# A change to a kernel

A Trainium2 kernel in Tile. Each change is traced through the code before it is run; then its result is given, and at the end why.

## The inputs

From the reference program:

~~~python
kernel_name = 'mk_xattn_ffn_d1_seqx_r4_a0ad05'
~~~

The reference program's inputs, by name, type and shape:

~~~text
x: float32 [4, 1024, 256]
ctx_1024: float32 [4, 77, 256]
L0_xattn_Wq: float32 [256, 256]
L0_xattn_Wkv: float32 [256, 512]
L0_xattn_Wout: float32 [256, 256]
L0_xattn_bout: float32 [256]
L0_ffn_w_fc: float32 [1024, 256]
L0_ffn_b_fc: float32 [1024]
L0_ffn_w_proj: float32 [256, 1024]
L0_ffn_b_proj: float32 [256]
~~~

## The kernel

This version passes the check below. Lines that stand in the diff are not repeated here, as marked.

~~~python
from collections import deque
from contextlib import ExitStack
import concourse.bass as bass
import concourse.tile as tile
from concourse import mybir
from concourse._compat import with_exitstack
from concourse.masks import make_identity
F32 = mybir.dt.float32
BF16 = mybir.dt.bfloat16
I32 = mybir.dt.int32
AF = mybir.ActivationFunctionType
ALU = mybir.AluOpType
AX = mybir.AxisListType
PSUM = bass.MemoryType.PSUM
P = 128
HEADS = 16
HD = 16
PAD = 32
HPC = P // HD
MXR = 1
HPG = 4
NG = HEADS // HPG
ICW = 512
EPS = 1e-5
NEG = -1e30
QBLK = 32
MBITS = 3
def merge(*lists):
    items = []
    for n, units in enumerate(lists):
        for i, u in enumerate(units):
            items.append(((i + 0.5) / len(units), n, u))
    items.sort(key=lambda t: t[:2])
    return [u for _, _, u in items]
@with_exitstack
def kernel_body(
    ctx: ExitStack,
    tc: tile.TileContext,
    x: bass.AP,
    mem: bass.AP,
    wq: bass.AP,
    wkv: bass.AP,
    wout: bass.AP,
    bout: bass.AP,
    w_fc: bass.AP,
    b_fc: bass.AP,
    w_proj: bass.AP,
    b_proj: bass.AP,
    out: bass.AP,
):
    nc = tc.nc
    B, N, D = x.shape
    M = mem.shape[1]
    HID = w_fc.shape[0]
    NT = N // P
    TT = B * NT
    KC = D // P
    HC = HID // P
    scale = HD ** -0.5
    xf = x.flatten_outer_dims()
    of = out.flatten_outer_dims()
    const = ctx.enter_context(tc.tile_pool(name="const", bufs=1))
# ... lines 63 to 87 stand in the diff
    tri = const.tile([P, ICW], F32, name="tri")
    nc.gpsimd.memset(tri, 0.0)
    nc.gpsimd.affine_select(
        out=tri[:, ZW:], in_=tri[:, ZW:], compare_op=ALU.is_ge, fill=NEG, base=0,
        pattern=[[-1, P]], channel_multiplier=1,
    )
    ones3 = const.tile([3, P], BF16, name="ones3")
    nc.gpsimd.memset(ones3, 1.0)
    ident4 = ident.rearrange("p (c r) -> p c r", r=PAD)
    negrow = const.tile([P, 1], F32, name="negrow")
    nc.vector.tensor_reduce(negrow, ident4[:, :, MXR], axis=AX.X, op=ALU.add, negate=True)
    identb = const.tile([P, P], BF16, name="identb")
    nc.vector.tensor_copy(identb, ident)
    NBIAS = 2 * D + HID
    bias3 = const.tile([3, NBIAS], BF16, name="bias3")
    B_OUT, B_PROJ, B_FC = 0, D, 2 * D
    def bias_parts(tile_of, lo, srcs):
        n = sum(src.shape[0] for src in srcs)
        braw = tile_of(n)
        at = 0
        for src in srcs:
            nc.scalar.dma_start(
                out=braw[:, at : at + src.shape[0]], in_=src.partition_broadcast(3)
            )
            at += src.shape[0]
        bacc_ = tile_of(n)
        part = tile_of(n).bitcast(BF16)[:, 0:n]
        into = bias3[:, lo : lo + n]
        def emit():
            for r in range(3):
                nc.vector.tensor_copy(part, braw)
                if r == 0:
                    nc.vector.tensor_scalar(bacc_, part, ident[0:3, 0:1], None, ALU.mult)
                else:
                    nc.vector.scalar_tensor_tensor(
                        bacc_ if r < 2 else into, part, ident[0:3, r : r + 1], bacc_,
                        ALU.mult, ALU.add,
                    )
                if r < 2:
                    nc.vector.tensor_sub(braw, braw, part)
# ... lines 128 to 136 stand in the diff
        v = small.tile([P, n], F32, name="v")
        nc.vector.tensor_scalar(v, mv[:, t0:t1, 1], EPS, None, ALU.add)
        y = small.tile([P, n], F32, name="y")
        nc.vector.tensor_scalar(
            y.bitcast(I32), v.bitcast(I32), -0.5, float(0x5F3759DF), ALU.mult, ALU.add
        )
        e = small.tile([P, n], F32, name="e")
        for step in range(3):
            nc.vector.tensor_mul(e, y, y)
# ... lines 146 to 157 stand in the diff
        )
# ... lines 159 to 170 stand in the diff
    mv2 = const.tile([P, TT, 2], F32, name="mv2")
    rstd2 = const.tile([P, TT], F32, name="rstd2")
# ... lines 173 to 186 stand in the diff
        KEYS = M + N
        NJ = -(-KEYS // P)
        NIC = N // ICW
        VP, VOFF, SUMROW = 2 * HD + 3, (0, 3), (1, PAD - 1)
        vaugs = [keep.tile([P, NJ, HPC * VP], F32, name=f"vaug{i}") for i in range(2)]
# ... lines 192 to 199 stand in the diff
        for i in range(2):
            nc.gpsimd.memset(qTs[i], 0.0)
        for i in range(2):
            nc.scalar.copy(kTs[i], negrow.broadcast_to([P, KEYS]))
        def clear_units():
            units = [lambda: nc.gpsimd.memset(vaugs[0], 1.0)]
            for i in range(2, NQK):
                units.append(lambda i=i: nc.gpsimd.memset(qTs[i], 0.0))
                units.append(
                    lambda i=i: nc.gpsimd.tensor_copy(kTs[i], negrow.broadcast_to([P, KEYS]))
                )
            return units + [lambda: nc.gpsimd.memset(vaugs[1], 1.0)]
        junk = keep.tile([P, ICW], BF16, name="junk")
        def s_tile(shape, dtype=F32):
# ... lines 214 to 258 stand in the diff
                    nc.tensor.matmul(
                        vp[:nj, :], xT[b][:, k, jt * P : jt * P + nj], wv[:, k, :],
                        start=(k == 0), stop=(k == KC - 1),
                    )
                base = vaugs[b % 2][:nj, jt, :]
                nc.scalar.copy(
                    bass.AP(
                        base.tensor, base.offset,
                        [base.ap[0], [VP, HPC], [VOFF[1], 2], [2, HD]],
                    ),
                    vp[:nj, :].rearrange("p (q e d) -> p q e d", e=2, d=HD),
                )
            return emit
# ... lines 272 to 282 stand in the diff
                for k in range(KC):
                    nc.tensor.matmul(
                        pp[:, :n],
                        w[:, k, hi * P : (hi + 1) * P],
                        xT[b][:, k, first + lo : first + lo + n],
# ... lines 288 to 310 stand in the diff
            return [qk_unit(hh, "k", p) for p in range(-(-KEYS // ICW))]
        def q_units(hh):
            return [qk_unit(hh, "q", p) for p in range(NIC)] + [move_unit(hh, "q")]
        def max_pieces():
            pieces = []
            for it in range(NT):
                n = M + (it + 1) * P
                many = -(-n // ICW)
                step = -(-n // (2 * many)) * 2
                cuts = [min(i * step, n) for i in range(many + 1)]
                pieces += [(it, cuts[i], cuts[i + 1], i, many) for i in range(many)]
            return pieces
        mxs = {}
        def max_matmul(kk, piece, c, sp):
            it, lo, hi, _, _ = piece
            rows = slice(c * PAD, (c + 1) * PAD)
            nc.tensor.matmul(
                sp[:, 0 : hi - lo], qTs[kk % NQK][rows, it * P : (it + 1) * P],
                kTs[kk % NQK][rows, lo:hi],
                start=True, stop=True,
            )
        def max_reduce(kk, piece, c, sp):
            it, lo, hi, i, many = piece
            w = hi - lo
            if i == 0:
                before = -3.0e38
            else:
                before = mxs[kk, it, c][:, i - 1 : i]
            if i == many - 1:
                col = (it // 4 * HPG + c) * 4 + it % 4
                into = mxps[kk % 2][:, col : col + 1]
                mask = tri[:, ICW - w : ICW]
            else:
                if i == 0:
                    mxs[kk, it, c] = small.tile([P, 2], F32, name="mx", bufs=8)
                into = mxs[kk, it, c][:, i : i + 1]
                mask = tri[:, 0:w]
            if i == 0 and many > 1:
                nc.vector.tensor_reduce(into, sp[:, 0:w], axis=AX.X, op=ALU.max)
            else:
                nc.vector.tensor_tensor_reduce(
                    junk[:, 0:w], sp[:, 0:w], mask, 1.0, before, ALU.add, ALU.max, into
                )
        def put_max(kk, half):
            mt = small.tile([P, PAD], F32, name="mt")
            nc.vector.transpose(mt, mxps[kk % 2])
            NQ, NI = P // PAD, ICW // P
            md = dram.tile([NQ, 2, HPG, NI, PAD], F32, name="md")
            nc.sync.dma_start(out=md.rearrange("q f c i j -> (q f c i) j"), in_=mt)
            nc.sync.dma_start(
                out=qTs[kk % NQK][MXR:P:PAD, half * ICW : (half + 1) * ICW].rearrange(
                    "c (i q j) -> c i q j", q=NQ, j=PAD
                ),
                in_=md[:, half].rearrange("q c i j -> c i q j"),
            )
        def score_pieces():
            pieces = []
            for ic in range(NIC):
                for t in range(NJ):
                    i0 = max(0, t * P - M, ic * ICW)
                    if i0 < (ic + 1) * ICW:
                        pieces.append((t, ic, i0, (ic + 1) * ICW))
            return pieces
        PIECES = score_pieces()
        LAST = {ic: max(n for n, p in enumerate(PIECES) if p[1] == ic) for ic in range(NIC)}
        pts, av = {}, {}
        def score_matmul(kk, n, c, st, e):
            t, ic, i0, i1 = PIECES[n]
            nj = min(P, KEYS - t * P)
            rows = slice(c * PAD, (c + 1) * PAD)
            nc.tensor.matmul(
                st[:nj, e, : i1 - i0], kTs[kk % NQK][rows, t * P : t * P + nj],
                qTs[kk % NQK][rows, i0:i1],
                start=True, stop=True,
            )
        def score_exp(kk, n, pair, st):
            t, ic, i0, i1 = PIECES[n]
            nj = min(P, KEYS - t * P)
            w = i1 - i0
            pt = ptp.tile([P, 2, ICW], F32, name="pt")
            nc.scalar.activation(pt[:nj, :, :w], st[:nj, :, :w], AF.Exp, scale=scale)
            base = i0 - (t * P - M)
            behind = min(w, nj - 1 - base)
            if behind > 0:
                nc.gpsimd.affine_select(
                    out=pt[:nj, :, :behind], in_=pt[:nj, :, :behind], compare_op=ALU.is_ge,
                    fill=0.0, base=base, pattern=[[0, 2], [1, behind]], channel_multiplier=-1,
                )
            pts[kk, n, pair] = pt
        def times_v(kk, n, part):
            b, g = divmod(kk, NG)
            t, ic, i0, i1 = PIECES[n]
            nj = min(P, KEYS - t * P)
            w = i1 - i0
            cut = w // 4 * 2 if w >= ICW // 2 else w
            lo, hi = (0, cut) if part == 0 else (cut, w)
            if t == 0 and part == 0:
                av[kk, ic] = ps_av.tile([P, ICW], F32, name="av_ps")
            acc = av[kk, ic]
            off = i0 - ic * ICW
            if lo < hi:
                for c in range(HPG):
                    v0 = (g * HPG + c) // 2 * VP + VOFF[c % 2]
                    nc.tensor.matmul(
                        acc[c * PAD : (c + 1) * PAD, off + lo : off + hi],
                        vaugs[b % 2][:nj, t, v0 : v0 + PAD],
                        pts[kk, n, c // 2][:nj, c % 2, lo:hi],
                        start=(t == 0 and part == 0),
                        stop=(n == LAST[ic]),
                        skip_group_check=True,
# ... lines 421 to 436 stand in the diff
            for e in range(2):
                nc.sync.dma_start(
# ... lines 439 to 507 stand in the diff
        ]
        w_units += [
            weight_unit(
                w_proj[r * P : (r + 1) * P, q * D : (q + 1) * D],
                wprT[:, q * KC : (q + 1) * KC, r * P : (r + 1) * P],
            )
            for r in range(D // P) for q in range(HID // D)
        ]
        MAXP = max_pieces()
        assert len(MAXP) == len(PIECES)
        STEPS = len(PIECES)
        HALF_AT = max(n for n, p in enumerate(MAXP) if p[0] < ICW // P)
        LAG = 2
        late = deque()
        LATER = 3
        clock = [0]
        pending = []
        carry = []
# ... lines 526 to 533 stand in the diff
            pending[:] = [p for p in pending if p[0] > clock[0]]
            for _, stage in sorted(due, key=lambda p: p[0]):
                stage()
        def first_step(n):
            st = ps_st.tile([P, 2, ICW], F32, name="st_ps")
            tops = [s_tile([P, ICW]), s_tile([P, ICW]), st[:, 0, :], st[:, 1, :]]
            for c, sp in enumerate(tops):
                max_matmul(0, MAXP[n], c, sp)
            for c, sp in enumerate(tops):
                max_reduce(0, MAXP[n], c, sp)
        def half_step(kk, n, pair):
            other = 1 - pair
            tops, st = [], None
            has_max, has_main = kk + 1 < B * NG, kk >= 0
            if has_main:
                st = ps_st.tile([P, 2, ICW], F32, name="st_ps")
            for e in range(2):
                if has_max:
                    tops.append(s_tile([P, ICW]))
                    max_matmul(kk + 1, MAXP[n], pair * 2 + e, tops[e])
                if has_main:
                    score_matmul(kk, n, other * 2 + e, st, e)
            for e, sp in enumerate(tops):
                max_reduce(kk + 1, MAXP[n], pair * 2 + e, sp)
            if has_main:
                score_exp(kk, n, other, st)
        def run(kk, extras):
# ... lines 561 to 569 stand in the diff
                        half_step(kk, n, pair)
                    elif pair == 0:
                        first_step(n)
                    if len(late) > LAG - 1:
                        k2, n2 = late[0]
                        times_v(k2, n2, pair)
                        if pair:
                            late.popleft()
                    if n == 1 and pair == 0 and kk >= 0:
                        put_max(kk, 1)
# ... lines 580 to 592 stand in the diff
        last = B * NG - 1
        pairs = B * NG // 2
        def bias_tile(n):
            return ptp.tile([P, 2, ICW], F32, name="pt").rearrange("p e n -> p (e n)")[0:3, 0:n]
# ... lines 597 to 703 stand in the diff
]
_OUTS = [((4, 1024, 256), "float32")]
def kernel(**inputs):
    import numpy as _np
    import concourse.bacc as _bacc
    import concourse.tile as _tile
    from concourse import mybir as _mybir
    from concourse.bass_utils import run_bass_kernel_spmd as _run
    nc = _bacc.Bacc("TRN2", target_bir_lowering=False, num_devices=1)
    arrays, args = {}, []
    for name in _INS:
        a = _np.ascontiguousarray(inputs[name])
        arrays[f"in_{name}_dram"] = a
        args.append(nc.dram_tensor(f"in_{name}_dram", a.shape, _mybir.dt.from_np(a.dtype), kind="ExternalInput").ap())
    for i, (shape, dtype) in enumerate(_OUTS):
        dt = _mybir.dt.from_np(_np.dtype(dtype))
        args.append(nc.dram_tensor(f"out_{i}_dram", shape, dt, kind="ExternalOutput").ap())
    with _tile.TileContext(nc) as tc:
        kernel_body(tc, *args)
    r = _run(nc, [arrays], core_ids=[0])
    got = tuple(r.results[0][f"out_{i}_dram"] for i in range(len(_OUTS)))
    return got[0]
~~~

## The check

Each version is built for the chip and then run in the instruction-level simulator with its race detector on. The run must end, and the outputs must be finite and agree with the reference within bounds. A version can fail by a data race, a semaphore race, a deadlock, NaN or inf, wrong values, a read of memory that it has not written, or a refusal by the build. The simulator fills memory that was never written with NaN and refuses most reads of bytes that still belong to an earlier tile. Tile gives a tile its slot at its first write; tiles of one tag take their slots in the order in which the code first writes them, while other ready work may be reordered; a deadlock over slots is found when the kernel is built. The race detector takes semaphore waits and drains, with what follows from them, as order. Queue order serves between TensorE's matmuls and transposes, except in the row-tile case below; on another engine it does not order a compute instruction's write after an earlier compute instruction's read, whatever the distance. It also counts as data races, when nothing orders them, two engines on one PSUM bank and 32-partition quadrant, reads included; two matmuls from different row tiles of one tiling mode into one bank and quadrant; and two Pool instructions in which different Q7 cores both read or both write the same 16 partitions, the cores being counted from each operand's start partition. A wait on an engine's compute instruction covers its earlier compute instructions. Most reads of SBUF or PSUM bytes last written under another tensor's name are refused, padding included.

## Change 1, to the kernel above

~~~diff
--- before.py
+++ after.py
@@ -63,25 +63,12 @@
     small = ctx.enter_context(tc.tile_pool(name="small", bufs=4))
     mode = ExitStack()
     mode.enter_context(tc.manual_schedule())
-    x_all = const.tile([P, TT, D], F32, name="x_all")
-    def load_x(t0, n):
-        nc.sync.dma_start(
-            out=x_all[:, t0 : t0 + n, :],
-            in_=xf[t0 * P : (t0 + n) * P, :].rearrange("(t p) d -> p t d", p=P),
-        )
-    for t0 in range(0, NT, 2):
-        load_x(t0, 2)
-    ctx_sb = const.tile([M, B, D], F32, name="ctx_sb")
-    nc.scalar.dma_start(out=ctx_sb, in_=mem.rearrange("b m d -> m b d"))
     wq_sb = const.tile([P, KC, D], F32, name="wq_sb")
     wk_sb = const.tile([P, KC, D], F32, name="wk_sb")
     wv = const.tile([P, KC, D], F32, name="wv")
     wo_sb = const.tile([P, KC, D], F32, name="wo_sb")
     for w, src in ((wk_sb, wkv[:, 0:D]), (wq_sb, wq), (wv, wkv[:, D : 2 * D]), (wo_sb, wout)):
         nc.scalar.dma_start(out=w, in_=src.rearrange("(k p) n -> p k n", p=P))
-    for b in range(1, B):
-        for half in range(2):
-            load_x(b * NT + half * NT // 2, NT // 2)
     ident = const.tile([P, P], F32, name="ident")
     make_identity(nc, ident)
     ZW = ICW - P
@@ -128,9 +115,9 @@
         return emit
     wfcT = const.tile([P, KC, HID], BF16, name="wfcT")
     wprT = const.tile([P, HC, D], BF16, name="wprT")
-    def stats(t, mv):
+    def stats(src, mv, t):
         st = small.tile([P, 6], F32, name="st")
-        nc.vector.bn_stats(st, x_all[:, t, :])
+        nc.vector.bn_stats(st, src)
         nc.vector.bn_aggr(mv[:, t, :], st)
     def inv_std(mv, rstd, t0, t1):
         n = t1 - t0
@@ -146,12 +133,14 @@
             nc.vector.tensor_mul(e, e, v)
             nc.vector.tensor_scalar(e, e, -0.5, 1.5, ALU.mult, ALU.add)
             nc.vector.tensor_mul(y if step < 2 else rstd[:, t0:t1], y, e)
-    def block_quant(pool, src, n, dst):
+    def quant_steps(src, n, tag):
         nb = n // QBLK
-        src3 = src.rearrange("p (n k) -> p n k", k=QBLK)
-        amax = small.tile([P, nb], F32, name=f"amax{n}")
-        nc.vector.tensor_reduce(amax, src3, axis=AX.X, op=ALU.max, apply_absolute_value=True)
-        mag = small.tile([P, nb], F32, name=f"mag{n}")
+        amax = small.tile([P, nb], F32, name=f"amax{tag}")
+        nc.vector.tensor_reduce(
+            amax, src.rearrange("p (n k) -> p n k", k=QBLK), axis=AX.X, op=ALU.max,
+            apply_absolute_value=True,
+        )
+        mag = small.tile([P, nb], F32, name=f"mag{tag}")
         nc.vector.tensor_scalar(
             mag.bitcast(I32), amax.bitcast(I32), 0x7F800000, 0x00400000,
             ALU.bitwise_and, ALU.bitwise_or,
@@ -159,12 +148,14 @@
         nc.vector.tensor_scalar(
             mag, mag, 1.5 * 2.0 ** -126, 2.0 ** (23 - MBITS), ALU.max, ALU.mult
         )
-        magb = mag.unsqueeze(2).broadcast_to([P, nb, QBLK])
-        up = pool.tile([P, n], F32, name=f"up{n}")
-        up3 = up.rearrange("p (n k) -> p n k", k=QBLK)
-        nc.vector.tensor_tensor(up3, src3, magb, ALU.add)
+        return mag
+    def quant_round(src, mag, dst):
+        n = src.shape[-1]
+        magb = mag.unsqueeze(2).broadcast_to([P, n // QBLK, QBLK])
+        src3 = src.rearrange("p (n k) -> p n k", k=QBLK)
+        nc.vector.tensor_tensor(src3, src3, magb, ALU.add)
         nc.gpsimd.tensor_tensor(
-            dst.rearrange("p (n k) -> p n k", k=QBLK), up3, magb, ALU.subtract
+            dst.rearrange("p (n k) -> p n k", k=QBLK), src3, magb, ALU.subtract
         )
     mv1 = const.tile([P, TT, 2], F32, name="mv1")
     rstd1 = const.tile([P, TT], F32, name="rstd1")
@@ -173,14 +164,19 @@
     with ExitStack() as actx:
         ap = lambda name, bufs, **kw: actx.enter_context(tc.tile_pool(name=name, bufs=bufs, **kw))
         keep = ap("keep", 1)
-        xtp = ap("xtp", 2)
-        osp = ap("osp", 3)
+        xtp = ap("xtp", 1)
+        xnp = ap("xnp", 2)
+        osp = ap("osp", 2)
         opp = ap("opp", 3)
         rbp = ap("rbp", 1)
+        X2 = 10
+        xrp = ap("xrp", X2)
+        HBUF = 4
+        hp_ = ap("hp", HBUF)
+        ffn = ap("ffn", 2)
         dram = ap("dram", 2, space=bass.MemoryType.DRAM)
-        work = ap("work", 3)
-        ptp = ap("ptp", 7)
-        wst = ap("wst", 2)
+        work = ap("work", 4)
+        ptp = ap("ptp", 6)
         ps_st = ap("ps_st", 2, space=PSUM)
         ps_av = ap("ps_av", 1, space=PSUM)
         ps_s = ap("ps_s", 3, space=PSUM)
@@ -192,8 +188,7 @@
         NQK = 4
         qTs = [keep.tile([P, N], F32, name=f"qT{i}") for i in range(NQK)]
         kTs = [keep.tile([P, KEYS], F32, name=f"kT{i}") for i in range(NQK)]
-        q_st = keep.tile([P, N], F32, name="q_st")
-        k_st = keep.tile([P, KEYS], F32, name="k_st")
+        qk_st = keep.tile([P, KEYS], F32, name="qk_st")
         mxps = [keep.tile([P, 2 * HPG * NT // 2], F32, name=f"mxp{i}") for i in range(2)]
         for i in range(2):
             nc.gpsimd.memset(mxps[i], 0.0)
@@ -214,45 +209,80 @@
             return ps_s.tile(shape, dtype, tag="s", name="s_ps")
         xT, o_pk, sums = {}, {}, {}
         normed = {b: 0 for b in range(B)}
-        def stats_unit(b, half):
+        projected = {b: 0 for b in range(B)}
+        HN = NT // 2
+        xn = {}
+        def cost(us, unit):
+            first = unit[0] if isinstance(unit, list) else unit
+            first.cost = us
+            return unit
+        XH = XQ = 4
+        held = {"xh": 0, "xq": 0, "hq": 0}
+        def room(tag, bufs):
+            return lambda: held[tag] < bufs
+        def load_unit(b, half):
             def emit():
-                n = NT // 2
-                for t in range(b * NT + half * n, b * NT + (half + 1) * n):
-                    stats(t, mv1)
-                if half == 1:
-                    inv_std(mv1, rstd1, b * NT, (b + 1) * NT)
+                t0 = b * NT + half * HN
+                xn[b, half] = xnp.tile([P, HN, D], F32, name="xn")
+                for i in range(0, HN, 2):
+                    nc.sync.dma_start(
+                        out=xn[b, half][:, i : i + 2, :],
+                        in_=xf[(t0 + i) * P : (t0 + i + 2) * P, :].rearrange(
+                            "(t p) d -> p t d", p=P
+                        ),
+                    )
             return emit
+        def stats_unit(b, part):
+            def emit():
+                half, i = divmod(part * 2, HN)
+                for j in range(i, i + 2):
+                    stats(xn[b, half][:, j, :], mv1, b * NT + half * HN + j)
+                if i + 2 == HN:
+                    inv_std(mv1, rstd1, b * NT + half * HN, b * NT + (half + 1) * HN)
+            return cost(1.5, emit)
         def norm_unit(b, it):
             t = b * NT + it
-            xhs = []
+            got = {}
             def scale_rows():
+                held["xh"] += 1
                 xh = work.tile([P, D], F32, name="xh")
                 nc.vector.tensor_scalar(
-                    xh, x_all[:, t, :], mv1[:, t, 0:1], rstd1[:, t : t + 1],
+                    xh, xn[b, it // HN][:, it % HN, :], mv1[:, t, 0:1], rstd1[:, t : t + 1],
                     ALU.subtract, ALU.mult,
                 )
-                xhs.append(xh)
+                got["xh"] = xh
             def turn():
-                xh = xhs.pop()
+                if it == 0:
+                    assert b == 0 or projected[b - 1] == 2 * KC
+                    xT[b] = xtp.tile([P, KC, KEYS], F32, name="xT")
                 tp = s_tile([P, KC, P])
                 for k in range(KC):
-                    nc.tensor.transpose(tp[:, k, :], xh[:, k * P : (k + 1) * P], ident)
+                    nc.tensor.transpose(tp[:, k, :], got["xh"][:, k * P : (k + 1) * P], ident)
+                held["xh"] -= 1
                 nc.scalar.copy(xT[b][:, :, M + it * P : M + (it + 1) * P], tp)
                 normed[b] += 1
-            return [scale_rows, turn]
+            scale_rows.ready = room("xh", XH)
+            return cost(0.8, [scale_rows, turn])
         def mem_unit(b):
-            def emit():
-                xT[b] = xtp.tile([P, KC, KEYS], F32, name="xT")
+            got = {}
+            def fetch():
+                held["xh"] += 1
+                got["m"] = work.tile([P, D], F32, name="xh")
+                nc.sync.dma_start(out=got["m"][:M, :], in_=mem[b])
+            def turn():
                 tp = s_tile([P, KC, M])
                 for k in range(KC):
                     nc.tensor.transpose(
-                        tp[:, k, :], ctx_sb[:, b, k * P : (k + 1) * P], ident[0:M, 0:M]
+                        tp[:, k, :], got["m"][:M, k * P : (k + 1) * P], ident[0:M, 0:M]
                     )
+                held["xh"] -= 1
                 nc.scalar.copy(xT[b][:, :, 0:M], tp)
-            return emit
+                normed[b] += 1
+            fetch.ready = room("xh", XH)
+            return cost(0.5, [fetch, turn])
         def v_unit(b, jt):
             def emit():
-                assert normed[b] == NT
+                assert normed[b] == NT + 1
                 nj = min(P, KEYS - jt * P)
                 vp = s_tile([P, D])
                 for k in range(KC):
@@ -272,11 +302,11 @@
         def qk_unit(hh, which, part):
             def emit():
                 b, hi = divmod(hh, KC)
-                assert normed[b] == NT
+                assert normed[b] == NT + 1
                 if which == "q":
-                    w, st, first, total = wq_sb, q_st, M, N
+                    w, first, total = wq_sb, M, N
                 else:
-                    w, st, first, total = wk_sb, k_st, 0, KEYS
+                    w, first, total = wk_sb, 0, KEYS
                 lo = part * ICW
                 n = min(ICW, total - lo)
                 pp = s_tile([P, ICW])
@@ -288,23 +318,26 @@
                         start=(k == 0),
                         stop=(k == KC - 1),
                     )
-                nc.scalar.copy(st[:, lo : lo + n], pp[:, :n])
-            return emit
+                nc.scalar.copy(qk_st[:, lo : lo + n], pp[:, :n])
+                projected[b] += lo + n == total
+            return cost(1.0, emit)
         def move_unit(hh, which):
             def emit():
-                st, into = (q_st, qTs) if which == "q" else (k_st, kTs)
+                into, n = (qTs, N) if which == "q" else (kTs, KEYS)
                 GR = HPG * HD
                 for i in range(2):
                     t = into[(hh * 2 + i) % NQK]
-                    nc.sync.dma_start(out=t[0:P:2, :], in_=st[i * GR : (i + 1) * GR, :])
+                    nc.sync.dma_start(out=t[0:P:2, :], in_=qk_st[i * GR : (i + 1) * GR, 0:n])
                     if which == "q":
                         nc.sync.dma_start(out=t[MXR:P:PAD, :], in_=t[MXR + 2 : P : PAD, :])
             return emit
         def batch_units(b):
-            return (
-                [stats_unit(b, 0), mem_unit(b), stats_unit(b, 1)]
-                + [norm_unit(b, it) for it in range(NT)]
-            )
+            first = [load_unit(b, 0), load_unit(b, 1)]
+            units = []
+            for half in range(2):
+                units += [stats_unit(b, half * HN // 2 + i) for i in range(HN // 2)]
+                units += [norm_unit(b, half * HN + i) for i in range(HN)]
+            return first, units + [mem_unit(b)]
         def v_units(b):
             return [v_unit(b, jt) for jt in range(NJ)]
         def k_units(hh):
@@ -421,16 +454,15 @@
                     )
             if n == LAST[ic] and part == 1:
                 pack(b, ic, g, av.pop((kk, ic)))
-        SPH = P // HEADS
-        sums_of = {}
+        packed = {}
+        divided = set()
         def pack(b, ic, g, acc):
             if g == 0:
                 o_pk[b, ic] = opp.tile([P, KC, ICW], F32, name="o_pk")
                 sums[b, ic] = dram.tile([HEADS, ICW], F32, name="sums")
-            sums_of[b, ic] = g + 1
+            hi, h = divmod(g * HPG, HPC)
             o_st = osp.tile([P, ICW], F32, name="o_st")
             nc.scalar.copy(o_st, acc)
-            hi, h = divmod(g * HPG, HPC)
             nc.sync.dma_start(
                 out=o_pk[b, ic][h * HD : (h + HPG) * HD, hi, :], in_=o_st[0:P:2, :]
             )
@@ -439,69 +471,162 @@
                     out=sums[b, ic][g * HPG + e : (g + 1) * HPG : 2, :],
                     in_=o_st[e * PAD + SUMROW[e] : P : 2 * PAD, :],
                 )
-        divided = set()
+            packed[b, ic] = g + 1
+        x2 = {}
+        done = {"out": 0, "round": 0, "wout": 0, "begun": 0}
+        SPH = P // HEADS
         def divide_unit(b, ic):
             got = {}
             def fetch():
-                assert sums_of[b, ic] == NG
-                sm = small.tile([P, ICW // SPH], F32, name="sm")
+                got["sm"] = small.tile([P, ICW // SPH], F32, name="sm", bufs=2)
                 nc.sync.dma_start(
-                    out=sm, in_=sums.pop((b, ic)).rearrange("h (s j) -> (h s) j", s=SPH)
+                    out=got["sm"], in_=sums.pop((b, ic)).rearrange("h (s j) -> (h s) j", s=SPH)
                 )
-                got["sm"] = sm
             def invert():
-                r = small.tile([P, ICW // SPH], F32, name="r")
+                r = small.tile([P, ICW // SPH], F32, name="r", bufs=2)
                 nc.vector.reciprocal(r, got["sm"])
-                rd = dram.tile([HEADS, ICW], F32, name="rd")
-                nc.sync.dma_start(out=rd.rearrange("h (s j) -> (h s) j", s=SPH), in_=r)
-                got["rd"] = rd
-            def spread():
-                rb = rbp.tile([P, KC, ICW], F32, name="rb")
-                for h in range(HEADS):
-                    nc.sync.dma_start(
-                        out=rb[h % HPC * HD : (h % HPC + 1) * HD, h // HPC, :],
-                        in_=got["rd"][h, :].partition_broadcast(HD),
-                    )
-                got["rb"] = rb
-            def scale_sums():
-                o = o_pk[b, ic]
-                for k in range(KC):
-                    nc.gpsimd.tensor_tensor(o[:, k, :], o[:, k, :], got["rb"][:, k, :], ALU.mult)
-                divided.add((b, ic))
-            fetch.ready = lambda: sums_of.get((b, ic)) == NG
-            return [fetch, invert, spread, lambda: None, scale_sums]
+                got["rd"] = dram.tile([HEADS, ICW], F32, name="rd")
+                nc.sync.dma_start(out=got["rd"].rearrange("h (s j) -> (h s) j", s=SPH), in_=r)
+                got["rb"] = rbp.tile([P, KC, ICW], F32, name="rb")
+            def spread(h):
+                def emit():
+                    for i in range(h, h + 2):
+                        nc.sync.dma_start(
+                            out=got["rb"][i % HPC * HD : (i % HPC + 1) * HD, i // HPC, :],
+                            in_=got["rd"][i, :].partition_broadcast(HD),
+                        )
+                return emit
+            def scale_sums(k):
+                def emit():
+                    o = o_pk[b, ic][:, k, :]
+                    nc.vector.tensor_mul(o, o, got["rb"][:, k, :])
+                    if k == KC - 1:
+                        divided.add((b, ic))
+                return emit
+            fetch.ready = lambda: packed.get((b, ic)) == NG
+            stages = [fetch, (4, invert)]
+            stages += [(LATER if h == 0 else 1, spread(h)) for h in range(0, HEADS, 2)]
+            return cost(0.6, stages + [(4, scale_sums(0)), (1, scale_sums(1))])
         def wout_unit(b, it):
-            def emit():
-                t = b * NT + it
-                assert (b, it * P // ICW) in divided
+            t = b * NT + it
+            ic = it * P // ICW
+            def fetch():
+                x2[t] = xrp.tile([P, D], F32, name="x2")
+                nc.sync.dma_start(out=x2[t], in_=xf[t * P : (t + 1) * P, :])
+            def project():
                 yp = s_tile([P, D])
                 for k in range(KC):
                     nc.tensor.matmul(
-                        yp, o_pk[b, it * P // ICW][:, k, it * P % ICW : it * P % ICW + P],
-                        wo_sb[:, k, :],
+                        yp, o_pk[b, ic][:, k, it * P % ICW : it * P % ICW + P], wo_sb[:, k, :],
                         start=(k == 0), stop=False,
                     )
                 nc.tensor.matmul(yp, ones3, bias3[:, B_OUT : B_OUT + D], start=False, stop=True)
-                nc.vector.tensor_add(x_all[:, t, :], x_all[:, t, :], yp)
-                stats(t, mv2)
-            emit.ready = lambda: (b, it * P // ICW) in divided
-            return emit
-        def end_units(b):
-            return [wout_unit(b, it) for it in range(NT)]
+                nc.vector.tensor_add(x2[t], x2[t], yp)
+                stats(x2[t], mv2, t)
+                done["wout"] += 1
+            fetch.ready = lambda: (b, ic) in divided and len(x2) - done["out"] < X2
+            return cost(1.8, [fetch, project])
+        def wout_units(b, half):
+            return [wout_unit(b, half * HN + i) for i in range(HN)]
+        xqT, hs, rooted = {}, {}, set()
+        def root_unit(b, half):
+            def emit():
+                inv_std(mv2, rstd2, b * NT + half * HN, b * NT + (half + 1) * HN)
+                rooted.add(b * NT // HN + half)
+            emit.ready = lambda: done["wout"] >= b * NT + (half + 1) * HN
+            return cost(1.5, emit)
+        def in_unit(t):
+            got = {}
+            def quantize():
+                done["begun"] += 1
+                held["xq"] += 1
+                xh = work.tile([P, D], F32, name="xh")
+                nc.vector.tensor_scalar(
+                    xh, x2[t], mv2[:, t, 0:1], rstd2[:, t : t + 1], ALU.subtract, ALU.mult
+                )
+                got["xq"] = ffn.tile([P, D], BF16, name="xq", bufs=XQ)
+                quant_round(xh, quant_steps(xh, D, "x"), got["xq"])
+            def turn():
+                tp = s_tile([P, KC, P], BF16)
+                for k in range(KC):
+                    nc.tensor.transpose(tp[:, k, :], got["xq"][:, k * P : (k + 1) * P], identb)
+                held["xq"] -= 1
+                xqT[t] = ffn.tile([P, KC, P], BF16, name="xqT", bufs=HBUF + 1)
+                nc.scalar.copy(xqT[t], tp)
+            quantize.ready = lambda: (
+                t // HN in rooted and done["begun"] - len(hs) <= HBUF
+                and held["xq"] < XQ and held["xh"] < XH
+            )
+            return cost(1.6, [quantize, turn])
+        def hidden_unit(tiles):
+            def emit():
+                for t in tiles:
+                    hp = ps_st.tile([P, 2, ICW], F32, name="st_ps")
+                    for n in range(HID // ICW):
+                        for k in range(KC):
+                            nc.tensor.matmul(
+                                hp[:, n, :], xqT[t][:, k, :],
+                                wfcT[:, k, n * ICW : (n + 1) * ICW],
+                                start=(k == 0), stop=False,
+                            )
+                        nc.tensor.matmul(
+                            hp[:, n, :], ones3,
+                            bias3[:, B_FC + n * ICW : B_FC + (n + 1) * ICW],
+                            start=False, stop=True,
+                        )
+                    hs[t] = hp_.tile([P, HID], F32, name="h")
+                    nc.scalar.activation(
+                        hs[t], hp.rearrange("p e n -> p (e n)"), AF.Gelu
+                    )
+            emit.ready = lambda: (
+                all(t in xqT for t in tiles) and len(hs) + len(tiles) - done["round"] <= HBUF
+            )
+            return cost(1.4 * len(tiles), emit)
+        def out_unit(t):
+            got = {}
+            def largest():
+                held["hq"] += 1
+                got["mag"] = quant_steps(hs[t], HID, "h")
+            def rounding():
+                got["hq"] = ffn.tile([P, HID], BF16, name="hq")
+                quant_round(hs[t], got["mag"], got["hq"])
+                done["round"] += 1
+            def turn():
+                tp = s_tile([P, HC, P], BF16)
+                for k in range(HC):
+                    nc.tensor.transpose(tp[:, k, :], got["hq"][:, k * P : (k + 1) * P], identb)
+                held["hq"] -= 1
+                got["hT"] = ffn.tile([P, HC, P], BF16, name="hT")
+                nc.scalar.copy(got["hT"], tp)
+            def project():
+                yp = s_tile([P, D])
+                for k in range(HC):
+                    nc.tensor.matmul(
+                        yp, got["hT"][:, k, :], wprT[:, k, :], start=(k == 0), stop=False
+                    )
+                nc.tensor.matmul(yp, ones3, bias3[:, B_PROJ : B_PROJ + D], start=False, stop=True)
+                nc.vector.tensor_add(x2[t], x2[t], yp)
+                nc.sync.dma_start(out=of[t * P : (t + 1) * P, :], in_=x2[t])
+                done["out"] += 1
+            largest.ready = lambda: t in hs and held["hq"] < 2
+            return cost(4.4, [largest, (1, rounding), turn, project])
         def weight_unit(src, into):
             got = {}
             def fetch():
-                got["w"] = wst.tile([P, D], F32, name="wf")
+                held["xq"] += 1
+                got["w"] = xrp.tile([P, D], F32, name="x2")
                 nc.sync.dma_start(out=got["w"], in_=src)
             def quantize():
-                got["wb"] = wst.tile([P, D], BF16, name="wfb")
-                block_quant(wst, got["w"], D, got["wb"])
+                got["wb"] = ffn.tile([P, D], BF16, name="xq", bufs=XQ)
+                quant_round(got["w"], quant_steps(got["w"], D, "x"), got["wb"])
             def turn():
                 tp = s_tile([P, KC, P], BF16)
                 for k in range(KC):
                     nc.tensor.transpose(tp[:, k, :], got["wb"][:, k * P : (k + 1) * P], identb)
+                held["xq"] -= 1
                 nc.scalar.copy(into, tp)
-            return [fetch, quantize, turn]
+            fetch.ready = room("xq", XQ)
+            return cost(1.6, [fetch, quantize, turn])
         w_units = [
             weight_unit(w_fc[r * P : (r + 1) * P, :], wfcT[:, :, r * P : (r + 1) * P])
             for r in range(HID // P)
@@ -526,8 +651,11 @@
         def begin(unit):
             stages = unit if isinstance(unit, list) else [unit]
             stages[0]()
-            for i, stage in enumerate(stages[1:]):
-                pending.append((clock[0] + (i + 1) * LATER, stage))
+            at = clock[0]
+            for stage in stages[1:]:
+                delay, stage = stage if isinstance(stage, tuple) else (LATER, stage)
+                at += delay
+                pending.append((at, stage))
         def tick():
             clock[0] += 1
             due = [p for p in pending if p[0] <= clock[0]]
@@ -561,9 +689,11 @@
             extras = carry + list(extras)
             carry.clear()
             todo = deque(extras)
-            spots = 2 * STEPS
+            first = lambda u: u[0] if isinstance(u, list) else u
+            price = lambda u: getattr(first(u), "cost", 0.2)
+            ready = lambda u: getattr(first(u), "ready", lambda: True)()
+            rate = sum(price(u) for u in extras) / (2 * STEPS - 2)
             share = 0.0
-            ready = lambda u: getattr(u[0] if isinstance(u, list) else u, "ready", lambda: True)
             for n in range(STEPS):
                 for pair in range(2):
                     if kk >= 0:
@@ -580,13 +710,11 @@
                     if n == HALF_AT + 2 and pair == 0 and kk + 1 < B * NG:
                         put_max(kk + 1, 0)
                     tick()
-                    share += len(extras) / spots
-                    while (
-                        todo
-                        and len(extras) - len(todo) < share - 1e-6
-                        and ready(todo[0])()
-                    ):
-                        begin(todo.popleft())
+                    share = min(share + rate, 2.5)
+                    while todo and share > 0 and ready(todo[0]):
+                        u = todo.popleft()
+                        share -= price(u)
+                        begin(u)
                 if kk >= 0:
                     late.append((kk, n))
             carry.extend(todo)
@@ -597,107 +725,72 @@
         biases = [
             bias_parts(bias_tile, B_OUT, [bout, b_proj]), bias_parts(bias_tile, B_FC, [b_fc]),
         ]
-        for u in batch_units(0):
-            if isinstance(u, list):
-                for stage in u:
-                    stage()
-            else:
-                u()
+        loads, units = batch_units(0)
+        for u in loads + units:
+            for stage in u if isinstance(u, list) else [u]:
+                stage()
         for u in k_units(0) + [move_unit(0, "k")] + q_units(0) + biases:
             u()
         run(-1, clear_units()[:1] + k_units(1) + v_units(0) + clear_units()[1:])
         for kk in range(last + 1):
             b, g = divmod(kk, NG)
-            extras = []
-            if kk % 2 == 0 and kk // 2 + 1 < pairs:
-                extras += [move_unit(kk // 2 + 1, "k")] + q_units(kk // 2 + 1)
-            wouts = []
-            if g == 0 and b > 0:
-                wouts = end_units(b - 1)
-                extras += [divide_unit(b - 1, 1)]
-            if b + 1 < B:
+            f = b - 1
+            extras, qs, loads, norms = [], [], [], []
+            if kk % 2 == 0:
+                if kk // 2 + 1 < pairs:
+                    extras.append(move_unit(kk // 2 + 1, "k"))
+                    qs = q_units(kk // 2 + 1)
+            if g == 0 and b + 1 < B:
+                loads, norms = batch_units(b + 1)
+            vs = v_units(b + 1) if b + 1 < B else []
+            if f >= 0 and g == 0:
+                extras.append(divide_unit(f, 1))
+            if f >= 0:
+                T = range(f * NT, (f + 1) * NT)
                 if g == 0:
-                    extras += batch_units(b + 1) + wouts
-                elif g >= 2:
-                    vs = v_units(b + 1)
-                    extras += vs[:5] if g == 2 else vs[5:]
+                    extras += loads + wout_units(f, 0) + qs + [root_unit(f, 0)]
+                    extras += merge(norms, wout_units(f, 1)) if norms else wout_units(f, 1)
+                    extras += [root_unit(f, 1)]
+                elif g == 1:
+                    extras += [in_unit(t) for t in T[:HN]] + [hidden_unit(T[:HN])]
+                    extras += [out_unit(T[0])] + [in_unit(t) for t in T[HN:]]
+                elif g == 2:
+                    extras += merge(vs[:5], [out_unit(t) for t in T[1:HN]]) + qs
+                    extras += [hidden_unit(T[HN:])]
+                else:
+                    extras += merge(vs[5:], [out_unit(t) for t in T[HN:]])
             else:
-                extras += wouts
-            if b == 0:
                 n = -(-len(w_units) // NG)
-                extras += w_units[g * n : (g + 1) * n]
-            if kk % 2 == 1 and (kk + 3) // 2 < pairs:
-                extras += k_units((kk + 3) // 2)
+                side = w_units[g * n : (g + 1) * n]
+                if g == 0:
+                    extras += loads + side[:2] + qs + norms + side[2:]
+                else:
+                    extras += side[:2] + qs + side[2:]
+                    extras += vs[:5] if g == 2 else vs[5:] if g == 3 else []
+            if kk % 2 == 1:
+                if (kk + 3) // 2 < pairs:
+                    extras += k_units((kk + 3) // 2)
             if g == NG - 1:
-                extras += [divide_unit(b, 0)]
+                extras.append(divide_unit(b, 0))
             run(kk, extras)
         while late:
             k2, n2 = late.popleft()
             times_v(k2, n2, 0)
             times_v(k2, n2, 1)
-        assert not carry
-        begin(divide_unit(B - 1, 1))
-        while pending:
+        T = range((B - 1) * NT, B * NT)
+        todo = list(carry) + wout_units(B - 1, 0) + [root_unit(B - 1, 0)]
+        todo.insert(0, divide_unit(B - 1, 1))
+        chain = lambda ts: [f for t in ts for f in (in_unit(t), hidden_unit([t]), out_unit(t))]
+        todo += merge(chain(T[:HN]), wout_units(B - 1, 1)) + [root_unit(B - 1, 1)]
+        todo += chain(T[HN:])
+        while todo or pending:
             tick()
-        for u in end_units(B - 1):
-            u()
+            for u in list(todo):
+                if getattr(u[0] if isinstance(u, list) else u, "ready", lambda: True)():
+                    todo.remove(u)
+                    begin(u)
+                    break
     mode.close()
-    inv_std(mv2, rstd2, 0, TT)
-    ffn = ctx.enter_context(tc.tile_pool(name="ffn", bufs=3))
-    ps_h = ctx.enter_context(tc.tile_pool(name="ps_h", bufs=2, space=PSUM))
-    ps_t = ctx.enter_context(tc.tile_pool(name="ps_t", bufs=1, space=PSUM))
-    ps_y = ctx.enter_context(tc.tile_pool(name="ps_y", bufs=2, space=PSUM))
-    xqT, hq = {}, {}
-    def in_unit(t):
-        xh = ffn.tile([P, D], F32, name="xh2")
-        nc.vector.tensor_scalar(
-            xh, x_all[:, t, :], mv2[:, t, 0:1], rstd2[:, t : t + 1], ALU.subtract, ALU.mult
-        )
-        xq = ffn.tile([P, D], BF16, name="xq")
-        block_quant(ffn, xh, D, xq)
-        tp = ps_t.tile([P, KC, P], BF16, name="xt_ps")
-        for k in range(KC):
-            nc.tensor.transpose(tp[:, k, :], xq[:, k * P : (k + 1) * P], identb)
-        xqT[t] = ffn.tile([P, KC, P], BF16, name="xqT")
-        nc.scalar.copy(xqT[t], tp)
-    def hid_unit(t):
-        hp = ps_h.tile([P, HID], F32, name="h_ps")
-        src = xqT.pop(t)
-        for n in range(HID // ICW):
-            cols = slice(n * ICW, (n + 1) * ICW)
-            for k in range(KC):
-                nc.tensor.matmul(
-                    hp[:, cols], src[:, k, :], wfcT[:, k, cols], start=(k == 0), stop=False
-                )
-            nc.tensor.matmul(
-                hp[:, cols], ones3, bias3[:, B_FC + n * ICW : B_FC + (n + 1) * ICW],
-                start=False, stop=True,
-            )
-        h = ffn.tile([P, HID], F32, name="h")
-        nc.scalar.activation(h, hp, AF.Gelu)
-        hq[t] = ffn.tile([P, HID], BF16, name="hq")
-        block_quant(ffn, h, HID, hq[t])
-    def out_unit(t):
-        src = hq.pop(t)
-        tp = ps_t.tile([P, HC, P], BF16, name="ht_ps")
-        for k in range(HC):
-            nc.tensor.transpose(tp[:, k, :], src[:, k * P : (k + 1) * P], identb)
-        hT = ffn.tile([P, HC, P], BF16, name="hT")
-        nc.scalar.copy(hT, tp)
-        yp = ps_y.tile([P, D], F32, name="y_ps")
-        for k in range(HC):
-            nc.tensor.matmul(yp, hT[:, k, :], wprT[:, k, :], start=(k == 0), stop=False)
-        nc.tensor.matmul(yp, ones3, bias3[:, B_PROJ : B_PROJ + D], start=False, stop=True)
-        y = ffn.tile([P, D], F32, name="y_sb")
-        nc.vector.tensor_add(y, x_all[:, t, :], yp)
-        nc.sync.dma_start(out=of[t * P : (t + 1) * P, :], in_=y)
-    for t in range(TT + 2):
-        if t < TT:
-            in_unit(t)
-        if 1 <= t <= TT:
-            hid_unit(t - 1)
-        if t >= 2:
-            out_unit(t - 2)
 _INS = [
     "x", "ctx_1024", "L0_xattn_Wq", "L0_xattn_Wkv", "L0_xattn_Wout", "L0_xattn_bout",
     "L0_ffn_w_fc", "L0_ffn_b_fc", "L0_ffn_w_proj", "L0_ffn_b_proj",
~~~

### Trace

1. Hunks in order.
- @@63: `x_all`, `ctx_sb` and their loads go.
- @@128, @@146, @@159: `stats` takes a source; `block_quant` splits into `quant_steps` and in-place `quant_round`.
- @@173: pools change: `xtp` 1, `xnp` 2, `osp` 2, `xrp` 10, `hp` 4, `ffn` 2, `work` 4, `ptp` 6. `rbp` stays 1.
- @@192: `q_st` and `k_st` become one `qk_st`.
- @@214, @@272, @@288: costs, `held` gates, loads per half batch, `mem_unit` last, `projected` counter.
- @@421, @@439: `packed`; `divide_unit` in many stages; wout, root, in, hidden and out units inside attention; weight units use tags `x2`, `xq`.
- @@526, @@561: `begin` accepts `(delay, stage)`; `run` paces by cost.
- @@597: new unit order, new tail, FFN section removed.

2. Sizes. M=77 satisfies `len(MAXP) == len(PIECES)`: MAXP has 1+1+1+2+2+2+2+3 = 14, PIECES has 5+9 = 14. So KEYS=1101, NJ=9, STEPS=14, 28 half steps per run, NT=8, HN=4, KC=2. Large pools in KiB: const about 23, keep about 59 at most, xtp 8.6, xnp 8, osp 4, opp 12, rbp 4, xrp 10, hp 16, ffn 12.5, work 4, ptp 24, small a few. That is about 190 against 208, so space closes.

3. Does the shared `qk_st` lose data? At start: k_units(0), k move, q_units(0) with its move. Run -1 writes k_units(1); run 0 begins with `move_unit(1, "k")`, then `qs`. Later, `k_units((kk+3)//2)` ends an odd run and the next even run's extras start with its move. `carry` is put in front, so order holds. These are traced tile accesses, so Tile waits for them.

4. Can `xT`, with one slot, be replaced early? `turn` at it=0 asserts `projected[b - 1] == 2 * KC`, i.e. 4. For batch 1 in run 0: k0, q0, k1 are done and `qs` (q1) stands before `norms`. `v_units(0)` ran in run -1. In later batches `qs` precedes `merge(norms, ...)`. `mem_unit` comes after the turn that creates `xT[b]`, and the assert `NT + 1` covers it. This closes.

5. Are the stats written before use? `stats_unit` parts 0..3 give (half, i) = (0,0),(0,2),(1,0),(1,2); `inv_std` runs at i+2==4, before that half's norms. `mem_unit` fills only 77 rows of `xh` and reads `got["m"][:M]`. Closed.

6. FFN slots. `hidden_unit(T[:4])` needs `len(hs) + 4 - round <= 4`; batch by batch this holds after the preceding roundings. `xqT` has 5 slots and `begun - len(hs) <= 4` admits five. `hq`: at most two held, released in `turn`. `hT`: turns at ticks 4 and 5, projects at 7 and 8, next turn at 8 sorted after the earlier-queued project. In-place `quant_round` writes with VectorE and then GpSimd reads, which is a traced dependency. PSUM use is via `ps_st` and `ps_s` tags only. These close.

7. `rb` has one slot. Stage offsets of `divide_unit`: fetch 0, invert 4, first spread 7, spreads 7 to 14 (h=0,2,..,14), `scale_sums` 18 and 19. Can two divides overlap? `divide_unit(b, 0)` is last in run g=3, `divide_unit(b, 1)` stands near the front of the next run.

8. Batch 1, run kk=7: extras are four v units (0.2 each), four out units (4.4 each), three k units (1.0 each), and the divide (0.6): total 22.0. Rate is 22/26. The divide begins when share is positive after 21.4 has been spent: j*22/26 > 21.4, so j = 26 of 28. A stall would only make it later. Relative to the next run's half step 0 (j=28 is 0) that is -2. Its spreads are at 5 to 12, its scalings at 16 and 17.

9. Run kk=8: the K move, then `divide_unit(1, 1)`. Its gate is `packed.get((b, ic)) == NG`. At the run's start `late` holds (7,12),(7,13). Step n=0 handles (7,12), n=1 handles (7,13); `pack` runs at n=1, pair=1, which is half step 4, before `tick()`. The divide begins at 4, since share has accumulated. Invert is at 8, first spread at 11.

10. At tick 11 the code emits the older divide's spread h=12 and then `rb`(1,1)'s first write. At tick 12 it emits the older divide's h=14 spread, still a write to `rb`(1,0), on the same sync queue. The new tile's first write needs the only slot of `rbp`. That slot is released after all accessors of `rb`(1,0), including the h=14 DMA behind it and the `tensor_mul` calls at 16 and 17. Body runs under `tc.manual_schedule()`. With the code's order kept on the sync queue, the spread at 11 waits for a DMA that stands after it: a cycle.

11. Does batch 0 already meet it? Run kk=3: four weights 6.4, v 0.8, k 3.0, divide 0.6 = 10.8; begin at j=25, relative -3. Last old spread is at 11, earlier in `pending` than the new first spread at 11, by the stable sort. Only the VectorE scalings at 15 and 16 come after, and these need no later sync DMA that the printed lines show. So batch 0 may merely stall, while batch 1 closes the cycle.

12. Could the scheduler move the h=14 spread ahead? That depends on `manual_schedule`, whose rules are not printed; if ready work were reordered on the sync queue the cycle would dissolve. In the old version the spread was one stage at +6 and scaling at +12, so a tile's spreads could not be split by another's first write.

13. Remaining places. `o_pk` with 3 slots: (b+1,1) is first written at step 1 of g=1, after `wout_units(f, 0)` project in g=0. The `x2` gate keeps at most ten. The tail begins units in list order where ready, with inserts behind the same gates. `mv2` halves are rooted after `done["wout"]` reaches its count. No wrong-value path appears.

14. Weighing: data ordering elsewhere closes. The slot overlap on `rb` between two divides is the one fault found, deterministic by the pacing arithmetic, and would be reported while the kernel is built. The forecast is a slot deadlock, with doubt only over how strictly the manual schedule keeps queue order.

Verdict before the run: it deadlocks (chance of passing: 35 in 100).

### Result

The version deadlocked.

~~~text
DeadlockException: Deadlock detected!
Tile rb_5690 (needed by I-5746, InstDMACopy from kernel.py::494) is waiting for a slot of tag 'rb' (without tag= or offset=, a tile's tag is its name) of pool 'rbp' (bufs=1); all of that tag's slots are held by rb_5562.
Tile s_ps_5892 (needed by I-5893, InstMatmult from kernel.py::360) is waiting for a slot of tag 's' of pool 'ps_s' (bufs=3); all of that tag's slots are held by s_ps_5870, s_ps_5873, s_ps_5889.
If the tiles on a line above must be live at the same time, raise bufs= for their tag or give some of them another tag.
  line 814, in kernel: with _tile.TileContext(nc) as tc:
~~~

## Trying a fix

Steps 8 to 10 found it: `rb_5690`, whose first write is `I-5746`, waits for the only `rbp` slot, held by `rb_5562`, while the older tile's last spread stands later on the sync queue. The `s_ps_5892` line, with `s_ps_5870`, `s_ps_5873` and `s_ps_5889`, is likely VectorE's resulting stall.

~~~diff
--- before.py
+++ after.py
@@ -169,5 +169,5 @@
         osp = ap("osp", 2)
         opp = ap("opp", 3)
-        rbp = ap("rbp", 1)
+        rbp = ap("rbp", 2)
         X2 = 10
         xrp = ap("xrp", X2)
~~~

At most two divides overlap, in the tail as well, and `sm` and `r` already have two slots each, so the second `rb` ends the wait. The tile adds 4 KiB per partition to about 190 of 208. The order of the code stays as traced, so no assert or gate moves. What remains is a later slot cycle, a race or a wrong value that the deadlock hid; the counts for `o_pk`, `hT` and `x2` close on paper. Chance of passing: 72 in 100.

The patched version passed the check.

The run confirms that a second `rbp` slot ends the wait, and that 4 KiB more per partition fits. The patch cures the fault for the check and keeps the staged spreads and the overlap of two divides; it gives up only that space. It does not show which batch met the cycle, nor that the `s_ps` wait came from VectorE. The patched version was not run on a chip.

## Why change 1 failed

The deciding rule is that one slot stays held until all accessors of its tile are done; it comes from the message and from how Tile allocates slots. That the sync queue keeps the code's order under `manual_schedule` fits the result. Before the change one `spread` stage issued all writes of a tile, so another tile's first write could not fall between them.

On a chip. The build stops while the instructions are being ordered, so no program exists and nothing reaches a chip.

The trace in hindsight. The forecast was right. Steps 8 to 10 decided it and hold on recount, though the message does not name the batch. Step 11 holds on recount too (10.2 over 10.8/26 gives j = 25), but its "may merely stall" for batch 0 was not run alone. Step 12 left open whether `manual_schedule` could lift the h=14 spread ahead; its rules are not printed, and the deadlock shows that nothing freed the slot. Step 2's space sum is approximate; the patched version adds 4 KiB to it and fits.

To carry over. When a change splits the writes of a tile in a one-slot pool into delayed stages, write out the stage ticks of two successive units. Check that no access to the first tile stands behind the second tile's first write on the same queue, or waits for work that stands behind it, or else that the pool has a slot for each. An access to the first tile that comes later on another queue and needs nothing from behind that write only delays it.
